# A change to a kernel

A Trainium2 kernel in Tile for eight cores. Each change is traced through the code before it is run; then its result is given, and at the end why.

## The inputs

From the reference program:

~~~python
kernel_name = 'mk_metaformer_d1_conv_nchw256_r4_e692e5'
~~~

The reference program's inputs, by name, type and shape, before any split over the cores:

~~~text
x: bfloat16 [16, 64, 32, 32]
L0_conv_w1: bfloat16 [64, 64, 2, 3]
L0_conv_gamma1: bfloat16 [64]
L0_conv_beta1: bfloat16 [64]
L0_conv_mean1: bfloat16 [64]
L0_conv_var1: bfloat16 [64]
L0_conv_w2: bfloat16 [64, 64, 2, 3]
L0_conv_gamma2: bfloat16 [64]
L0_conv_beta2: bfloat16 [64]
L0_conv_mean2: bfloat16 [64]
L0_conv_var2: bfloat16 [64]
L0_ffn_gate_w: bfloat16 [64, 16]
L0_ffn_gate_b: bfloat16 [16]
L0_ffn_w1: bfloat16 [16, 64, 128]
L0_ffn_w2: bfloat16 [16, 64, 128]
L0_ffn_w3: bfloat16 [16, 128, 64]
~~~

## The kernel

This version passes the check below.

~~~python
from concourse import bass, mybir, tile
from concourse.libnrt import PhysicalAddress, physical_to_logical_core_id
from concourse.masks import make_identity
from concourse.replica_groups import get_dma_mask_from_physical
BF = mybir.dt.bfloat16
F32 = mybir.dt.float32
ACT = mybir.ActivationFunctionType
OP = mybir.AluOpType
AX = mybir.AxisListType
NE = 16
NSEL = 4
YS = ()
TAPS = [(i, j) for i in range(2) for j in range(3)]
def input_shard_spec():
    return {"x": (("core_a", "core_b", "hbm"), None, None, None)}
def kernel(tc, ins, outs):
    nc = tc.nc
    out = outs[0][:]
    ins = {k: v[:] for k, v in ins.items()}
    mm = nc.tensor.matmul
    act = nc.scalar.activation
    V, G = nc.vector, nc.gpsimd
    with tc.sbuf_pool(name="const", bufs=1) as cp, \
         tc.sbuf_pool(name="work", bufs=1) as wp, \
         tc.sbuf_pool(name="stream", bufs=3) as sp, \
         tc.tile_pool(name="dram", bufs=1, space=bass.MemoryType.DRAM) as dp, \
         tc.psum_pool(name="psum", bufs=1) as pp, \
         tc.manual_schedule(engines={mybir.EngineType.PE, mybir.EngineType.Activation, mybir.EngineType.DVE}):
        def pair(name):
            return pp.tile([128, 2, 512], F32, name=name, tag="pair", bufs=2)
        def single(name):
            return pp.tile([128, 512], F32, name=name, tag="single", bufs=3)
        def accum(name):
            return pp.tile([128, 512], F32, name=name, tag="acc", bufs=1)
        x_sb = cp.tile([128, 1024], BF, name="x_sb")
        xv = ins["x"].rearrange("b c h w -> (b c) (h w)")
        wr = [cp.tile([64, 64, 6], BF, name=f"wraw{k}") for k in (1, 2)]
        bnv = [cp.tile([4, 64], BF, name=f"bnv{k}") for k in range(2)]
        nc.scalar.preload_act_table_set("natural_log_exp_and_others")
        nc.sync.dma_start(out=x_sb[:, 0:512], in_=xv[:, 0:512])
        nc.sync.dma_start(out=wr[0][:], in_=ins["L0_conv_w1"].rearrange("o i a b -> o i (a b)"))
        nc.sync.dma_start(out=x_sb[:, 512:1024], in_=xv[:, 512:1024])
        nc.sync.dma_start(out=wr[1][:], in_=ins["L0_conv_w2"].rearrange("o i a b -> o i (a b)"))
        ident = cp.tile([128, 128], BF, name="ident")
        with tc.manual_schedule(engines={mybir.EngineType.Pool}):
            make_identity(nc, ident[:])
            for k, nm in enumerate(("var1", "var2", "gamma1", "gamma2")):
                nc.gpsimd.dma_start(out=bnv[0][k:k + 1, :], in_=ins["L0_conv_" + nm].unsqueeze(0))
        for k, nm in enumerate(("beta1", "beta2", "mean1", "mean2")):
            nc.sync.dma_start(out=bnv[1][k:k + 1, :], in_=ins["L0_conv_" + nm].unsqueeze(0))
        gw = cp.tile([128, 2, NE], BF, name="gw")
        G.memset(gw[:], 0.0)
        for b in range(2):
            nc.sync.dma_start(out=gw[64 * b:64 * b + 64, b, :], in_=ins["L0_ffn_gate_w"])
        gbr = cp.tile([2, 8, NE], BF, name="gbr")
        w1 = cp.tile([128, NE, 128], BF, name="w1")
        w2 = cp.tile([128, NE, 128], BF, name="w2")
        w3 = cp.tile([128, NE, 64], BF, name="w3")
        zero = cp.tile([128, 512], BF, name="zero")
        V.memset(zero[:], 0.0)
        def keep_warm(n, cols=256):
            warm = single("warm")
            for _ in range(n):
                mm(warm[:, 0:cols], zero[:, 0:128], zero[:, 0:cols], start=True, stop=True)
        keep_warm(5, 512)
        J = cp.tile([128, 128], BF, name="J")
        V.memset(J[:], 0.0)
        V.memset(J[0:64, 0:64], 1.0 / 64)
        V.memset(J[64:128, 64:128], 1.0 / 64)
        eps6 = cp.tile([128, 1], F32, name="eps6")
        V.memset(eps6[:], 1e-6)
        eps5 = cp.tile([128, 1], F32, name="eps5")
        V.memset(eps5[:], 1e-5)
        Wb = [cp.tile([128, 6, 128], BF, name=f"Wb{k}") for k in range(2)]
        s_pad = cp.tile([128, 33, 34], BF, name="s_pad")
        a_pad = cp.tile([128, 33, 34], BF, name="a_pad")
        V.memset(s_pad[:, 32, :], 0.0)
        V.memset(s_pad[:, 0:32, 0:1], 0.0)
        V.memset(s_pad[:, 0:32, 33:34], 0.0)
        V.memset(Wb[0][0:64, :, 64:128], 0.0)
        V.memset(Wb[0][64:128, :, 0:64], 0.0)
        C = cp.tile([128, 128], BF, name="C")
        V.tensor_sub(C[:], ident[:], J[:])
        V.memset(a_pad[:, 32, :], 0.0)
        V.memset(a_pad[:, 0:32, 0:1], 0.0)
        V.memset(a_pad[:, 0:32, 33:34], 0.0)
        V.memset(Wb[1][0:64, :, 64:128], 0.0)
        V.memset(Wb[1][64:128, :, 0:64], 0.0)
        ones2 = cp.tile([2, 128], BF, name="ones2")
        V.memset(ones2[:], 1.0)
        tie = cp.tile([1, 8, NE], F32, name="tie")
        G.iota(tie[:], pattern=[[0, 8], [1, NE]], base=0, channel_multiplier=0, allow_small_or_imprecise_dtypes=True)
        tieb = cp.tile([1, 8, NE], BF, name="tieb")
        G.tensor_scalar(tieb[:], tie[:], -(2.0 ** -20), None, OP.mult)
        sel = cp.tile([128, NSEL, 4, 2, 64], BF, name="sel")
        for e in range(NSEL):
            G.tensor_copy(sel[:, e], ident[:, 8 * e:8 * e + 8].rearrange("p (b k) -> p k b", b=2)
                          .unsqueeze(3).to_broadcast([128, 4, 2, 64]))
        nc.sync.dma_start(out=gbr[1:2, :, :], in_=tieb[:])
        nc.sync.dma_start(out=gbr[0:1, :, :], in_=ins["L0_ffn_gate_b"].unsqueeze(0).unsqueeze(1).to_broadcast([1, 8, NE]))
        for b in range(2):
            nc.sync.dma_start(out=w1[64 * b:64 * b + 64, :, :], in_=ins["L0_ffn_w1"].rearrange("e d h -> d e h"))
        for b in range(2):
            nc.sync.dma_start(out=w2[64 * b:64 * b + 64, :, :], in_=ins["L0_ffn_w2"].rearrange("e d h -> d e h"))
        nc.sync.dma_start(out=w3[:], in_=ins["L0_ffn_w3"].rearrange("e h o -> h e o"))
        def cs(c):
            return slice(512 * c, 512 * c + 512)
        d = pair("d")
        ws, wt = {}, {}
        def wsign(k):
            ws[k] = wp.tile([64, 6, 64], BF, name=f"ws{k}")
            act(ws[k][:].rearrange("o t i -> o i t"), wr[k][:], ACT.Sign)
        def wtrans(k, rhs):
            wt[k] = single(f"wt{k}")
            for t in range(6):
                for b in range(2):
                    mm(wt[k][64 * b:64 * b + 64, 64 * t:64 * t + 64], ws[k][:, t, :], rhs, start=True, stop=True)
        def wevac(k):
            wv = wt[k][:, 0:384].rearrange("p (t o) -> p t o", o=64)
            V.tensor_copy(Wb[k][0:64, :, 0:64], wv[0:64])
            nc.scalar.copy(Wb[k][64:128, :, 64:128], wv[64:128])
        def centre(c):
            mm(d[:, c, :], C[:], x_sb[:, cs(c)], start=True, stop=True)
        def sgn(c):
            act(s_pad[:, 16 * c:16 * c + 16, 1:33], d[:, c, :].rearrange("p (h w) -> p h w", w=32), ACT.Sign)
        def conv(dst, W, src, r0, r1, taps=range(6), last=True):
            for k in taps:
                i, j = TAPS[k]
                mm(dst, W[:, k, :], src[:, r0 + i:r1 + i, j:j + 32], start=k == 0, stop=last and k == 5)
        def thr(r0, r1, src):
            V.tensor_scalar(a_pad[:, r0:r1, 1:33], src.rearrange("p (h w) -> p h w", w=32),
                            inv[:, 0:1], nb[:, 0:1], OP.mult, OP.is_gt)
        def square(src):
            q = sp.tile([128, 512], BF, name="dq", bufs=4)
            act(q[:], src, ACT.Square)
            return q
        def variance(q):
            v = single("var")
            mm(v[:], J[:], q[:], start=True, stop=True)
            return v
        def rstd(var, eps):
            ln = sp.tile([128, 512], F32, name="ln")
            rs = sp.tile([128, 512], F32, name="rs")
            act(ln[:], var[:], ACT.Ln, bias=eps[:])
            act(rs[:], ln[:], ACT.Exp, scale=-0.5)
            return rs
        y = wp.tile([128, 1024], BF, name="y")
        x1 = wp.tile([128, 1024], BF, name="x1")
        t = wp.tile([128, 1024], BF, name="t")
        wsign(0)
        centre(0)
        keep_warm(4, 128)
        sgn(0)
        wtrans(0, ident[0:64, 0:64])
        centre(1)
        keep_warm(6, 128)
        wevac(0)
        sgn(1)
        bnp = single("bnp")
        for b in range(2):
            mm(bnp[64 * b:64 * b + 64, 0:4], bnv[0][:], ident[0:4, 0:4], start=True, stop=True)
        lnv = wp.tile([128, 2], F32, name="lnv")
        rsv = wp.tile([128, 2], F32, name="rsv")
        act(lnv[:], bnp[:, 0:2], ACT.Ln, bias=eps5[:])
        act(rsv[:], lnv[:], ACT.Exp, scale=-0.5)
        wsign(1)
        inv = wp.tile([128, 2], F32, name="inv")
        nb = wp.tile([128, 2], F32, name="nb")
        dg = wp.tile([64, 64], BF, name="dg")
        b2 = wp.tile([128, 1], F32, name="b2")
        V.tensor_tensor(inv[:], bnp[:, 2:4], rsv[:], OP.mult)
        V.tensor_scalar(dg[:], ident[0:64, 0:64], inv[0:64, 1:2], None, OP.mult)
        q0 = square(d[:, 0, :])
        q1 = square(d[:, 1, :])
        c1 = pair("c1")
        conv(c1[:, 0, :], Wb[0], s_pad, 0, 16)
        bnq = single("bnq")
        for b in range(2):
            mm(bnq[64 * b:64 * b + 64, 0:4], bnv[1][:], ident[0:4, 0:4], start=True, stop=True)
        V.tensor_tensor(nb[:], bnq[:, 2:4], inv[:], OP.mult)
        V.tensor_tensor(nb[:], nb[:], bnq[:, 0:2], OP.subtract)
        V.tensor_scalar(b2[:], nb[:, 1:2], -1.0, None, OP.mult)
        row = bnq[:, 32:64]
        conv(row, Wb[0], s_pad, 16, 17)
        wtrans(1, dg[:])
        v0 = variance(q0)
        thr(0, 16, c1[:, 0, :])
        wevac(1)
        thr(16, 17, row)
        conv(c1[:, 1, :], Wb[0], s_pad, 16, 32)
        rs0 = rstd(v0, eps6)
        v1 = variance(q1)
        thr(17, 32, c1[:, 1, 32:512])
        V.tensor_tensor(y[:, cs(0)], d[:, 0, :], rs0[:], OP.mult)
        rs1 = rstd(v1, eps6)
        V.tensor_tensor(y[:, cs(1)], d[:, 1, :], rs1[:], OP.mult)
        z = [None, None]
        z[0] = single("z0")
        conv(z[0][:], Wb[1], a_pad, 0, 16, last=False)
        mm(z[0][:], ident[:], y[:, cs(0)], start=False, stop=True)
        d2 = pair("d2")
        z[1] = single("z1")
        def relu(c):
            r = sp.tile([128, 512], BF, name="r")
            act(r[:], z[c][:], ACT.Relu, bias=b2[:])
            return r
        def residual(c, r):
            V.tensor_tensor(x1[:, cs(c)], x_sb[:, cs(c)], r[:], OP.add)
        r0 = relu(0)
        conv(z[1][:], Wb[1], a_pad, 16, 32, taps=range(4), last=False)
        residual(0, r0)
        mm(d2[:, 0, :], C[:], x1[:, cs(0)], start=True, stop=True)
        q0 = square(d2[:, 0, :])
        conv(z[1][:], Wb[1], a_pad, 16, 32, taps=range(4, 6), last=False)
        v0 = variance(q0)
        mm(z[1][:], ident[:], y[:, cs(1)], start=False, stop=True)
        rs0 = rstd(v0, eps5)
        V.tensor_tensor(t[:, cs(0)], d2[:, 0, :], rs0[:], OP.mult)
        r1 = relu(1)
        residual(1, r1)
        keep_warm(4, 512)
        GBs = []
        gp = []
        def gate_logits(c):
            p = accum(f"gate{c}")
            lp = p[:, 0:128]
            mm(lp, ones2[:], gbr[:].rearrange("p k e -> p (k e)"), start=True, stop=False)
            for k in range(4):
                mm(lp[:, 32 * k:32 * k + 32], t[:, 512 * c + 128 * k:512 * c + 128 * k + 128],
                   gw[:].rearrange("p b e -> p (b e)"), start=False, stop=k == 3)
            gp.append(p)
            return lp.rearrange("p (q e) -> p q e", e=NE)
        G2 = [{}, {}]
        def gate_top2(c, L):
            sh = [128, 8, NE]
            g = G2[c]
            for nm in ("oh0", "oh1", "L2", "S", "D"):
                g[nm] = wp.tile(sh, F32, name=f"{nm}{c}")
            for nm in ("m1", "m2"):
                g[nm] = wp.tile([128, 8, 1], F32, name=f"{nm}{c}")
            g["dl"] = wp.tile([128, 8], F32, name=f"dl{c}")
            g["th"] = wp.tile([128, 8], F32, name=f"th{c}")
            V.reduce_max(g["m1"][:, :, 0], L, axis=AX.X)
            V.tensor_tensor(g["oh0"][:], L, g["m1"][:].to_broadcast(sh), OP.is_equal)
            V.scalar_tensor_tensor(g["L2"][:], g["oh0"][:], -1e30, L, OP.mult, OP.add)
            V.reduce_max(g["m2"][:, :, 0], g["L2"][:], axis=AX.X)
            V.tensor_tensor(g["dl"][:], g["m1"][:].rearrange("p q o -> p (q o)"),
                            g["m2"][:].rearrange("p q o -> p (q o)"), OP.subtract)
        def gate_act(c):
            g = G2[c]
            if c == 0:
                act(g["th"][:], g["dl"][:], ACT.Exp, scale=-1.0)
            else:
                act(g["th"][:], g["dl"][:], ACT.Tanh, scale=0.5)
        def gate_hot(c):
            g = G2[c]
            V.tensor_tensor(g["oh1"][:], g["L2"][:], g["m2"][:].to_broadcast([128, 8, NE]), OP.is_equal)
            if c == 0:
                g["S"] = g["oh1"]
            else:
                V.tensor_tensor(g["S"][:], g["oh0"][:], g["oh1"][:], OP.add)
            V.tensor_tensor(g["D"][:], g["oh0"][:], g["oh1"][:], OP.subtract)
        def gate_mix(c):
            g = G2[c]
            th = g["th"]
            if c == 0:
                V.tensor_scalar(th[:], th[:], 1.0, None, OP.add)
                V.reciprocal(th[:], th[:])
            Gt = wp.tile([128, NE, 8], BF, name=f"Gt{c}")
            Dv = g["D"][:]
            V.tensor_tensor(Dv, Dv, th[:].unsqueeze(2).to_broadcast([128, 8, NE]), OP.mult)
            V.tensor_tensor(Gt[:].rearrange("p e (b k) -> p k b e", b=2), Dv.rearrange("p (k b) e -> p k b e", b=2),
                            g["S"][:].rearrange("p (k b) e -> p k b e", b=2), OP.add)
            g["Gt"] = Gt
        def gate_out(c):
            g = gp[c][:, 128:256]
            mm(g, G2[c]["Gt"][:].rearrange("p e q -> p (e q)"), ident[:], start=True, stop=True)
            GT = wp.tile([128, 128], BF, name=f"GT{c}")
            nc.scalar.copy(GT[:], g)
            gd = dp.tile([128, 128], BF, name=f"gd{c}")
            nc.sync.dma_start(out=gd[:], in_=GT[:])
            GB = wp.tile([128, NE, 512], BF, name=f"GB{c}")
            gv = gd[:].rearrange("(e b k) f -> b e (k f)", b=2, k=4)
            cuts = (NSEL, 8, 12, 16) if c == 0 else (0, 4, 8, 12, 16)
            for e0, e1 in zip(cuts[:-1], cuts[1:]):
                for b in range(2):
                    nc.sync.dma_start(out=GB[64 * b:64 * b + 64, e0:e1, :],
                                      in_=gv[b, e0:e1, :].unsqueeze(0).to_broadcast([64, e1 - e0, 512]))
            GBs.append(GB)
            return GT
        def gate_sel(e, GT):
            gs = single("gsel")
            for k in range(4):
                mm(gs[:, 128 * k:128 * k + 128], sel[:, e, k].rearrange("p b c -> p (b c)"), GT[:], start=True, stop=True)
            return gs
        Sm, Hm, Te = {}, {}, {}
        accs = {}
        def up1(c, e):
            s = sp.tile([128, 2, 512], BF, name="s", bufs=7)
            ps = [single("h1") for _ in range(2)]
            for b in range(2):
                mm(ps[b][:], w1[64 * b:64 * b + 64, e, :], t[64 * b:64 * b + 64, cs(c)], start=True, stop=True)
            for b in range(2):
                act(s[:, b, :], ps[b][:], ACT.Silu)
            Sm[c, e] = s
        def gated(c, e, eng=G, gate=None):
            te = sp.tile([128, 512], BF, name="te", bufs=8)
            eng.tensor_tensor(te[:], t[:, cs(c)], GBs[c][:, e, :] if gate is None else gate[:], OP.mult)
            Te[c, e] = te
        H2 = {}
        def up2(c, e):
            p = pair("h2")
            te = Te[c, e]
            for b in range(2):
                mm(p[:, b, :], w2[64 * b:64 * b + 64, e, :], te[64 * b:64 * b + 64, :], start=True, stop=True)
            if e in YS:
                yb = sp.tile([128, 2, 512], BF, name="yb", bufs=2)
                nc.scalar.copy(yb[:], p[:])
                p = yb
            H2[c, e] = p
        def prod(c, e):
            h = sp.tile([128, 2, 512], BF, name="h", bufs=7)
            V.tensor_tensor(h[:], H2[c, e][:], Sm[c, e][:], OP.mult)
            Hm[c, e] = h
        def down(c, e):
            if c not in accs:
                accs[c] = accum("acc")
            for b in range(2):
                mm(accs[c][64 * b:64 * b + 64, :], w3[:, e, :], Hm[c, e][:, b, :], start=e == 0, stop=e == NE - 1)
        def down2(c, e):
            down(c, e)
            down(c, e + 1)
        ov = out.rearrange("(r b) c h w -> (b c) r (h w)", b=2)
        def send_to_rank0(c, parts):
            n = 512 // parts
            mine = [wp.tile([128, n], BF, name=f"mine{c}{q}") for q in range(parts)]
            at = [slice(512 * c + n * q, 512 * c + n * q + n) for q in range(parts)]
            for q in range(parts):
                V.scalar_tensor_tensor(mine[q][:], accs[c][:, n * q:n * q + n], 1.0 if c == 0 else 0.5, x1[:, at[q]], OP.mult, OP.add)
            ev = inbox
            with tc.collective(replica_groups=[list(range(8))], shared_outs=[v[:] for v in ev], sems=parts) as cc:
                for arm in tc.SwitchCoreId([mybir.EngineType.Pool]):
                    phys = int(arm) % 128
                    rank = arm.logical % 8
                    chip = {physical_to_logical_core_id(p, arm.node_id_4) % 8: p for p in range(phys - phys % 8, phys - phys % 8 + 8)}
                    if rank == 0:
                        inc = sum(bin(get_dma_mask_from_physical(chip[r], phys)).count("1") for r in range(1, 8))
                        cc.wait_entry_barrier(synchronizes=[v[:] for v in ev])
                        for q in range(parts):
                            cc.wait_inc(cc.sems[q], inc, acquire=[ev[q][:]])
                    else:
                        to = PhysicalAddress.from_phys(chip[0], node_id=arm.node_id_4)
                        for q in range(parts):
                            cc.remote_dma(ev[q][:, rank, :], mine[q][:], remote_sem=cc.sems[q], pid=to.pnc, routing_id=to.rid,
                                          dma_engine_mask=get_dma_mask_from_physical(phys, chip[0]))
            for q in range(parts):
                nc.sync.dma_start(out=ov[:, 0:1, at[q]], in_=mine[q][:].unsqueeze(1))
                nc.sync.dma_start(out=ov[:, 1:8, at[q]], in_=ev[q][:, 1:8, :])
        def finish(c, parts):
            n = 512 // parts
            mine = [wp.tile([128, n], BF, name=f"mine{c}{q}") for q in range(parts)]
            ev = [wp.tile([128, 8, n], BF, name=f"every{c}{q}") for q in range(parts)]
            at = [slice(512 * c + n * q, 512 * c + n * q + n) for q in range(parts)]
            for q in range(parts):
                V.scalar_tensor_tensor(mine[q][:], accs[c][:, n * q:n * q + n], 1.0 if c == 0 else 0.5, x1[:, at[q]], OP.mult, OP.add)
            with tc.collective(replica_groups=[list(range(8))], shared_outs=[v[:] for v in ev], sems=parts) as cc:
                for q in range(parts):
                    cc.remote_dma_broadcast_einops(ev[q][:], mine[q][:], remote_sem=cc.sems[q], repeat="R p f -> S p R f")
                for q in range(parts):
                    cc.wait_inc(cc.sems[q], 16, acquire=[ev[q][:]])
                    nc.sync.dma_start(out=ov[:, :, at[q]], in_=ev[q][:])
        inbox = [wp.tile([128, 8, 256], BF, name=f"inbox{q}") for q in range(2)]
        for v in inbox:
            G.memset(v[:], 0.0)
        L0 = gate_logits(0)
        mm(d2[:, 1, :], C[:], x1[:, cs(1)], start=True, stop=True)
        keep_warm(4, 512)
        q1 = square(d2[:, 1, :])
        v1 = variance(q1)
        keep_warm(6, 512)
        gate_top2(0, L0)
        gate_act(0)
        ln1 = sp.tile([128, 512], F32, name="ln")
        rs1 = sp.tile([128, 512], F32, name="rs")
        act(ln1[:], v1[:], ACT.Ln, bias=eps5[:])
        act(rs1[:], ln1[:], ACT.Exp, scale=-0.5)
        gate_hot(0)
        gate_mix(0)
        GT = gate_out(0)
        nc.scalar.preload_act_table_set("silu_and_others")
        V.tensor_tensor(t[:, cs(1)], d2[:, 1, :], rs1[:], OP.mult)
        gs = [gate_sel(e, GT) for e in range(2)]
        gated(0, 0, V, gs[0])
        gated(0, 1, V, gs[1])
        up1(0, 0)
        L1 = gate_logits(1)
        up2(0, 0)
        for e in range(2, NSEL):
            g = gate_sel(e, GT)
            nc.scalar.copy(GBs[0][:, e, :], g[:])
        gate_top2(1, L1)
        up1(0, 1)
        gate_act(1)
        up1(0, 2)
        for e in range(2, 5):
            gated(0, e)
        seq = [(c, e) for c in range(2) for e in range(NE)]
        N = len(seq)
        for n in range(N):
            if n + 5 < N:
                gated(*seq[n + 5])
            if n + 1 < N:
                up2(*seq[n + 1])
            prod(*seq[n])
            if n == 0:
                gate_hot(1)
                gate_mix(1)
            if n == 1:
                gate_out(1)
            if n >= 2:
                down(*seq[n - 2])
            if n + 3 < N:
                up1(*seq[n + 3])
            if n >= 2 and seq[n - 2] == (0, NE - 1):
                finish(0, 1)
        down2(*seq[N - 2])
        send_to_rank0(1, 2)
~~~

## The check

Each version is built for the chip and then run in the instruction-level simulator with its race detector on. The run must end, and the outputs must be finite and agree with the reference within bounds. A version can fail by a data race, a semaphore race, a deadlock, NaN or inf, wrong values, a read of memory that it has not written, or a refusal by the build. The simulator fills memory that was never written with NaN and refuses most reads of bytes that still belong to an earlier tile. Tile gives a tile its slot at its first write; tiles of one tag take their slots in the order in which the code first writes them, while other ready work may be reordered; a deadlock over slots is found when the kernel is built. The race detector takes semaphore waits and drains, with what follows from them, as order. Queue order serves between TensorE's matmuls and transposes, except in the row-tile case below; on another engine it does not order a compute instruction's write after an earlier compute instruction's read, whatever the distance. It also counts as data races, when nothing orders them, two engines on one PSUM bank and 32-partition quadrant, reads included; two matmuls from different row tiles of one tiling mode into one bank and quadrant; and two Pool instructions in which different Q7 cores both read or both write the same 16 partitions, the cores being counted from each operand's start partition. A wait on an engine's compute instruction covers its earlier compute instructions. Most reads of SBUF or PSUM bytes last written under another tensor's name are refused, padding included.

## Change 1, to the kernel above

~~~diff
--- before.py
+++ after.py
@@ -40,14 +40,14 @@
         nc.sync.dma_start(out=x_sb[:, 0:512], in_=xv[:, 0:512])
         nc.sync.dma_start(out=wr[0][:], in_=ins["L0_conv_w1"].rearrange("o i a b -> o i (a b)"))
         nc.sync.dma_start(out=x_sb[:, 512:1024], in_=xv[:, 512:1024])
+        for k, nm in enumerate(("var1", "var2", "gamma1", "gamma2")):
+            nc.sync.dma_start(out=bnv[0][k:k + 1, :], in_=ins["L0_conv_" + nm].unsqueeze(0))
         nc.sync.dma_start(out=wr[1][:], in_=ins["L0_conv_w2"].rearrange("o i a b -> o i (a b)"))
         ident = cp.tile([128, 128], BF, name="ident")
         with tc.manual_schedule(engines={mybir.EngineType.Pool}):
             make_identity(nc, ident[:])
-            for k, nm in enumerate(("var1", "var2", "gamma1", "gamma2")):
-                nc.gpsimd.dma_start(out=bnv[0][k:k + 1, :], in_=ins["L0_conv_" + nm].unsqueeze(0))
-        for k, nm in enumerate(("beta1", "beta2", "mean1", "mean2")):
-            nc.sync.dma_start(out=bnv[1][k:k + 1, :], in_=ins["L0_conv_" + nm].unsqueeze(0))
+            for k, nm in enumerate(("beta1", "beta2", "mean1", "mean2")):
+                nc.gpsimd.dma_start(out=bnv[1][k:k + 1, :], in_=ins["L0_conv_" + nm].unsqueeze(0))
         gw = cp.tile([128, 2, NE], BF, name="gw")
         G.memset(gw[:], 0.0)
         for b in range(2):
@@ -62,7 +62,8 @@
             warm = single("warm")
             for _ in range(n):
                 mm(warm[:, 0:cols], zero[:, 0:128], zero[:, 0:cols], start=True, stop=True)
-        keep_warm(5, 512)
+        keep_warm(4, 512)
+        keep_warm(1, 128)
         J = cp.tile([128, 128], BF, name="J")
         V.memset(J[:], 0.0)
         V.memset(J[0:64, 0:64], 1.0 / 64)
@@ -71,21 +72,19 @@
         V.memset(eps6[:], 1e-6)
         eps5 = cp.tile([128, 1], F32, name="eps5")
         V.memset(eps5[:], 1e-5)
-        Wb = [cp.tile([128, 6, 128], BF, name=f"Wb{k}") for k in range(2)]
+        Wb = [cp.tile([128, 6, 64], BF, name=f"Wb{k}") for k in range(2)]
         s_pad = cp.tile([128, 33, 34], BF, name="s_pad")
         a_pad = cp.tile([128, 33, 34], BF, name="a_pad")
         V.memset(s_pad[:, 32, :], 0.0)
         V.memset(s_pad[:, 0:32, 0:1], 0.0)
         V.memset(s_pad[:, 0:32, 33:34], 0.0)
-        V.memset(Wb[0][0:64, :, 64:128], 0.0)
-        V.memset(Wb[0][64:128, :, 0:64], 0.0)
         C = cp.tile([128, 128], BF, name="C")
         V.tensor_sub(C[:], ident[:], J[:])
         V.memset(a_pad[:, 32, :], 0.0)
         V.memset(a_pad[:, 0:32, 0:1], 0.0)
         V.memset(a_pad[:, 0:32, 33:34], 0.0)
-        V.memset(Wb[1][0:64, :, 64:128], 0.0)
-        V.memset(Wb[1][64:128, :, 0:64], 0.0)
+        ident2 = cp.tile([128, 128], BF, name="ident2")
+        V.tensor_scalar(ident2[:], ident[:], 2.0, None, OP.mult)
         ones2 = cp.tile([2, 128], BF, name="ones2")
         V.memset(ones2[:], 1.0)
         tie = cp.tile([1, 8, NE], F32, name="tie")
@@ -105,28 +104,34 @@
         nc.sync.dma_start(out=w3[:], in_=ins["L0_ffn_w3"].rearrange("e h o -> h e o"))
         def cs(c):
             return slice(512 * c, 512 * c + 512)
-        d = pair("d")
+        d = [pair(f"d{c}")[:, 0, :] for c in range(2)]
         ws, wt = {}, {}
         def wsign(k):
             ws[k] = wp.tile([64, 6, 64], BF, name=f"ws{k}")
             act(ws[k][:].rearrange("o t i -> o i t"), wr[k][:], ACT.Sign)
         def wtrans(k, rhs):
-            wt[k] = single(f"wt{k}")
+            if k not in wt:
+                wt[k] = single(f"wt{k}")
             for t in range(6):
                 for b in range(2):
                     mm(wt[k][64 * b:64 * b + 64, 64 * t:64 * t + 64], ws[k][:, t, :], rhs, start=True, stop=True)
         def wevac(k):
             wv = wt[k][:, 0:384].rearrange("p (t o) -> p t o", o=64)
-            V.tensor_copy(Wb[k][0:64, :, 0:64], wv[0:64])
-            nc.scalar.copy(Wb[k][64:128, :, 64:128], wv[64:128])
+            nc.scalar.copy(Wb[k][:], wv)
+        def add_y(c):
+            for b in range(2):
+                p = slice(64 * b, 64 * b + 64)
+                mm(z[c][p, :], ident[p, p], y[p, cs(c)], start=False, stop=True)
         def centre(c):
-            mm(d[:, c, :], C[:], x_sb[:, cs(c)], start=True, stop=True)
+            mm(d[c], C[:], x_sb[:, cs(c)], start=True, stop=True)
         def sgn(c):
-            act(s_pad[:, 16 * c:16 * c + 16, 1:33], d[:, c, :].rearrange("p (h w) -> p h w", w=32), ACT.Sign)
+            act(s_pad[:, 16 * c:16 * c + 16, 1:33], d[c].rearrange("p (h w) -> p h w", w=32), ACT.Sign)
         def conv(dst, W, src, r0, r1, taps=range(6), last=True):
             for k in taps:
                 i, j = TAPS[k]
-                mm(dst, W[:, k, :], src[:, r0 + i:r1 + i, j:j + 32], start=k == 0, stop=last and k == 5)
+                for b in range(2):
+                    p = slice(64 * b, 64 * b + 64)
+                    mm(dst[p], W[p, k, :], src[p, r0 + i:r1 + i, j:j + 32], start=k == 0, stop=last and k == 5)
         def thr(r0, r1, src):
             V.tensor_scalar(a_pad[:, r0:r1, 1:33], src.rearrange("p (h w) -> p h w", w=32),
                             inv[:, 0:1], nb[:, 0:1], OP.mult, OP.is_gt)
@@ -153,53 +158,54 @@
         sgn(0)
         wtrans(0, ident[0:64, 0:64])
         centre(1)
-        keep_warm(6, 128)
         wevac(0)
+        keep_warm(4, 128)
         sgn(1)
-        bnp = single("bnp")
-        for b in range(2):
-            mm(bnp[64 * b:64 * b + 64, 0:4], bnv[0][:], ident[0:4, 0:4], start=True, stop=True)
+        q0 = square(d[0])
         lnv = wp.tile([128, 2], F32, name="lnv")
         rsv = wp.tile([128, 2], F32, name="rsv")
-        act(lnv[:], bnp[:, 0:2], ACT.Ln, bias=eps5[:])
-        act(rsv[:], lnv[:], ACT.Exp, scale=-0.5)
-        wsign(1)
         inv = wp.tile([128, 2], F32, name="inv")
         nb = wp.tile([128, 2], F32, name="nb")
         dg = wp.tile([64, 64], BF, name="dg")
         b2 = wp.tile([128, 1], F32, name="b2")
+        bnp = single("bnp")
+        c1 = [accum("c1a"), single("c1b")]
+        def bn_rows(k):
+            for b in range(2):
+                mm(bnp[64 * b:64 * b + 64, 4 * k:4 * k + 4], bnv[k][:], ident[0:4, 0:4], start=True, stop=True)
+        conv(c1[0][:], Wb[0], s_pad, 0, 16, taps=range(2))
+        bn_rows(0)
+        bn_rows(1)
+        act(lnv[:], bnp[:, 0:2], ACT.Ln, bias=eps5[:])
+        act(rsv[:], lnv[:], ACT.Exp, scale=-0.5)
         V.tensor_tensor(inv[:], bnp[:, 2:4], rsv[:], OP.mult)
         V.tensor_scalar(dg[:], ident[0:64, 0:64], inv[0:64, 1:2], None, OP.mult)
-        q0 = square(d[:, 0, :])
-        q1 = square(d[:, 1, :])
-        c1 = pair("c1")
-        conv(c1[:, 0, :], Wb[0], s_pad, 0, 16)
-        bnq = single("bnq")
-        for b in range(2):
-            mm(bnq[64 * b:64 * b + 64, 0:4], bnv[1][:], ident[0:4, 0:4], start=True, stop=True)
-        V.tensor_tensor(nb[:], bnq[:, 2:4], inv[:], OP.mult)
-        V.tensor_tensor(nb[:], nb[:], bnq[:, 0:2], OP.subtract)
+        wsign(1)
+        V.tensor_tensor(nb[:], bnp[:, 6:8], inv[:], OP.mult)
+        V.tensor_tensor(nb[:], nb[:], bnp[:, 4:6], OP.subtract)
         V.tensor_scalar(b2[:], nb[:, 1:2], -1.0, None, OP.mult)
-        row = bnq[:, 32:64]
+        q1 = square(d[1])
+        conv(c1[0][:], Wb[0], s_pad, 0, 16, taps=range(2, 6))
+        wt[1] = single("wt1")
+        row = wt[1][:, 384:416]
         conv(row, Wb[0], s_pad, 16, 17)
         wtrans(1, dg[:])
         v0 = variance(q0)
-        thr(0, 16, c1[:, 0, :])
+        thr(0, 16, c1[0][:])
         wevac(1)
         thr(16, 17, row)
-        conv(c1[:, 1, :], Wb[0], s_pad, 16, 32)
+        conv(c1[1][:], Wb[0], s_pad, 16, 32, taps=range(2))
         rs0 = rstd(v0, eps6)
-        v1 = variance(q1)
-        thr(17, 32, c1[:, 1, 32:512])
-        V.tensor_tensor(y[:, cs(0)], d[:, 0, :], rs0[:], OP.mult)
-        rs1 = rstd(v1, eps6)
-        V.tensor_tensor(y[:, cs(1)], d[:, 1, :], rs1[:], OP.mult)
+        V.tensor_tensor(y[:, cs(0)], d[0], rs0[:], OP.mult)
         z = [None, None]
         z[0] = single("z0")
-        conv(z[0][:], Wb[1], a_pad, 0, 16, last=False)
-        mm(z[0][:], ident[:], y[:, cs(0)], start=False, stop=True)
-        d2 = pair("d2")
-        z[1] = single("z1")
+        conv(z[0][:], Wb[1], a_pad, 0, 16, taps=range(3), last=False)
+        v1 = variance(q1)
+        conv(z[0][:], Wb[1], a_pad, 0, 16, taps=range(3, 6), last=False)
+        rs1 = rstd(v1, eps6)
+        add_y(0)
+        conv(c1[1][:], Wb[0], s_pad, 16, 32, taps=range(2, 6))
+        d2 = [pair(f"d2{c}")[:, 0, :] for c in range(2)]
         def relu(c):
             r = sp.tile([128, 512], BF, name="r")
             act(r[:], z[c][:], ACT.Relu, bias=b2[:])
@@ -207,18 +213,20 @@
         def residual(c, r):
             V.tensor_tensor(x1[:, cs(c)], x_sb[:, cs(c)], r[:], OP.add)
         r0 = relu(0)
-        conv(z[1][:], Wb[1], a_pad, 16, 32, taps=range(4), last=False)
         residual(0, r0)
-        mm(d2[:, 0, :], C[:], x1[:, cs(0)], start=True, stop=True)
-        q0 = square(d2[:, 0, :])
-        conv(z[1][:], Wb[1], a_pad, 16, 32, taps=range(4, 6), last=False)
+        thr(17, 32, c1[1][:, 32:512])
+        V.tensor_tensor(y[:, cs(1)], d[1], rs1[:], OP.mult)
+        mm(d2[0], C[:], x1[:, cs(0)], start=True, stop=True)
+        q0 = square(d2[0])
+        z[1] = single("z1")
+        conv(z[1][:], Wb[1], a_pad, 16, 32, taps=range(1), last=False)
         v0 = variance(q0)
-        mm(z[1][:], ident[:], y[:, cs(1)], start=False, stop=True)
+        conv(z[1][:], Wb[1], a_pad, 16, 32, taps=range(1, 6), last=False)
+        add_y(1)
         rs0 = rstd(v0, eps5)
-        V.tensor_tensor(t[:, cs(0)], d2[:, 0, :], rs0[:], OP.mult)
+        V.tensor_tensor(t[:, cs(0)], d2[0], rs0[:], OP.mult)
         r1 = relu(1)
         residual(1, r1)
-        keep_warm(4, 512)
         GBs = []
         gp = []
         def gate_logits(c):
@@ -231,7 +239,7 @@
             gp.append(p)
             return lp.rearrange("p (q e) -> p q e", e=NE)
         G2 = [{}, {}]
-        def gate_top2(c, L):
+        def gate_steps(c, L):
             sh = [128, 8, NE]
             g = G2[c]
             for nm in ("oh0", "oh1", "L2", "S", "D"):
@@ -239,44 +247,49 @@
             for nm in ("m1", "m2"):
                 g[nm] = wp.tile([128, 8, 1], F32, name=f"{nm}{c}")
             g["dl"] = wp.tile([128, 8], F32, name=f"dl{c}")
-            g["th"] = wp.tile([128, 8], F32, name=f"th{c}")
+            th = wp.tile([128, 8], F32, name=f"th{c}")
             V.reduce_max(g["m1"][:, :, 0], L, axis=AX.X)
+            yield
             V.tensor_tensor(g["oh0"][:], L, g["m1"][:].to_broadcast(sh), OP.is_equal)
+            yield
             V.scalar_tensor_tensor(g["L2"][:], g["oh0"][:], -1e30, L, OP.mult, OP.add)
+            yield
             V.reduce_max(g["m2"][:, :, 0], g["L2"][:], axis=AX.X)
+            yield
             V.tensor_tensor(g["dl"][:], g["m1"][:].rearrange("p q o -> p (q o)"),
                             g["m2"][:].rearrange("p q o -> p (q o)"), OP.subtract)
-        def gate_act(c):
-            g = G2[c]
             if c == 0:
-                act(g["th"][:], g["dl"][:], ACT.Exp, scale=-1.0)
+                act(th[:], g["dl"][:], ACT.Exp, scale=-1.0)
             else:
-                act(g["th"][:], g["dl"][:], ACT.Tanh, scale=0.5)
-        def gate_hot(c):
-            g = G2[c]
-            V.tensor_tensor(g["oh1"][:], g["L2"][:], g["m2"][:].to_broadcast([128, 8, NE]), OP.is_equal)
+                act(th[:], g["dl"][:], ACT.Tanh, scale=0.5)
+            V.tensor_tensor(g["oh1"][:], g["L2"][:], g["m2"][:].to_broadcast(sh), OP.is_equal)
+            yield
             if c == 0:
                 g["S"] = g["oh1"]
             else:
                 V.tensor_tensor(g["S"][:], g["oh0"][:], g["oh1"][:], OP.add)
             V.tensor_tensor(g["D"][:], g["oh0"][:], g["oh1"][:], OP.subtract)
-        def gate_mix(c):
-            g = G2[c]
-            th = g["th"]
+            yield
             if c == 0:
                 V.tensor_scalar(th[:], th[:], 1.0, None, OP.add)
                 V.reciprocal(th[:], th[:])
             Gt = wp.tile([128, NE, 8], BF, name=f"Gt{c}")
             Dv = g["D"][:]
             V.tensor_tensor(Dv, Dv, th[:].unsqueeze(2).to_broadcast([128, 8, NE]), OP.mult)
+            yield
             V.tensor_tensor(Gt[:].rearrange("p e (b k) -> p k b e", b=2), Dv.rearrange("p (k b) e -> p k b e", b=2),
                             g["S"][:].rearrange("p (k b) e -> p k b e", b=2), OP.add)
             g["Gt"] = Gt
+            yield
+            g["GT"] = gate_out(c)
         def gate_out(c):
             g = gp[c][:, 128:256]
             mm(g, G2[c]["Gt"][:].rearrange("p e q -> p (e q)"), ident[:], start=True, stop=True)
             GT = wp.tile([128, 128], BF, name=f"GT{c}")
-            nc.scalar.copy(GT[:], g)
+            if c == 0:
+                V.tensor_copy(GT[:], g)
+            else:
+                nc.scalar.copy(GT[:], g)
             gd = dp.tile([128, 128], BF, name=f"gd{c}")
             nc.sync.dma_start(out=gd[:], in_=GT[:])
             GB = wp.tile([128, NE, 512], BF, name=f"GB{c}")
@@ -288,55 +301,55 @@
                                       in_=gv[b, e0:e1, :].unsqueeze(0).to_broadcast([64, e1 - e0, 512]))
             GBs.append(GB)
             return GT
-        def gate_sel(e, GT):
-            gs = single("gsel")
+        def gate_sel(e, GT, gs):
             for k in range(4):
                 mm(gs[:, 128 * k:128 * k + 128], sel[:, e, k].rearrange("p b c -> p (b c)"), GT[:], start=True, stop=True)
-            return gs
         Sm, Hm, Te = {}, {}, {}
         accs = {}
-        def up1(c, e):
-            s = sp.tile([128, 2, 512], BF, name="s", bufs=7)
+        def up1(c, e, lo=0, hi=512):
+            s = sp.tile([128, 2, 512], BF, name="s", bufs=7)[:, :, 0:hi - lo]
             ps = [single("h1") for _ in range(2)]
             for b in range(2):
-                mm(ps[b][:], w1[64 * b:64 * b + 64, e, :], t[64 * b:64 * b + 64, cs(c)], start=True, stop=True)
-            for b in range(2):
-                act(s[:, b, :], ps[b][:], ACT.Silu)
-            Sm[c, e] = s
+                mm(ps[b][:, 0:hi - lo], w1[64 * b:64 * b + 64, e, :], t[64 * b:64 * b + 64, 512 * c + lo:512 * c + hi], start=True, stop=True)
+            for b in range(2):
+                act(s[:, b, :], ps[b][:, 0:hi - lo], ACT.Silu)
+            Sm[c, e, lo] = s
         def gated(c, e, eng=G, gate=None):
             te = sp.tile([128, 512], BF, name="te", bufs=8)
-            eng.tensor_tensor(te[:], t[:, cs(c)], GBs[c][:, e, :] if gate is None else gate[:], OP.mult)
+            eng.tensor_tensor(te[:], t[:, cs(c)], GBs[c][:, e, :] if gate is None else gate, OP.mult)
             Te[c, e] = te
         H2 = {}
-        def up2(c, e):
-            p = pair("h2")
+        def up2(c, e, lo=0, hi=512):
+            p = pair("h2")[:, :, 0:hi - lo]
             te = Te[c, e]
             for b in range(2):
-                mm(p[:, b, :], w2[64 * b:64 * b + 64, e, :], te[64 * b:64 * b + 64, :], start=True, stop=True)
-            if e in YS:
-                yb = sp.tile([128, 2, 512], BF, name="yb", bufs=2)
-                nc.scalar.copy(yb[:], p[:])
-                p = yb
-            H2[c, e] = p
-        def prod(c, e):
-            h = sp.tile([128, 2, 512], BF, name="h", bufs=7)
-            V.tensor_tensor(h[:], H2[c, e][:], Sm[c, e][:], OP.mult)
-            Hm[c, e] = h
-        def down(c, e):
-            if c not in accs:
-                accs[c] = accum("acc")
-            for b in range(2):
-                mm(accs[c][64 * b:64 * b + 64, :], w3[:, e, :], Hm[c, e][:, b, :], start=e == 0, stop=e == NE - 1)
-        def down2(c, e):
-            down(c, e)
-            down(c, e + 1)
+                mm(p[:, b, :], w2[64 * b:64 * b + 64, e, :], te[64 * b:64 * b + 64, lo:hi], start=True, stop=True)
+            H2[c, e, lo] = p
+        def prod(c, e, lo=0, hi=512):
+            h = sp.tile([128, 2, 512], BF, name="h", bufs=7)[:, :, 0:hi - lo]
+            V.tensor_tensor(h, H2[c, e, lo], Sm[c, e, lo], OP.mult)
+            Hm[c, e, lo] = h
+        SPLIT = 3
+        part = wp.tile([128, 512], F32, name="part")
+        def down(c, e, lo=0, hi=512):
+            half = hi - lo < 512
+            key = (c, half)
+            if key not in accs:
+                accs[key] = accum("acc")
+                if c == 1 and not half:
+                    mm(accs[key][:], ident2[:], x1[:, cs(1)], start=True, stop=False)
+            for b in range(2):
+                mm(accs[key][64 * b:64 * b + 64, lo:hi], w3[:, e, :], Hm[c, e, lo][:, b, :],
+                   start=e == 0 and c == 0 or half and e == NE - SPLIT, stop=e == NE - 1 or c == 1 and e == NE - SPLIT - 1)
+            if c == 1 and e == NE - SPLIT - 1:
+                act(part[:], accs[key][:], ACT.Copy, scale=0.5)
         ov = out.rearrange("(r b) c h w -> (b c) r (h w)", b=2)
-        def send_to_rank0(c, parts):
-            n = 512 // parts
-            mine = [wp.tile([128, n], BF, name=f"mine{c}{q}") for q in range(parts)]
-            at = [slice(512 * c + n * q, 512 * c + n * q + n) for q in range(parts)]
-            for q in range(parts):
-                V.scalar_tensor_tensor(mine[q][:], accs[c][:, n * q:n * q + n], 1.0 if c == 0 else 0.5, x1[:, at[q]], OP.mult, OP.add)
+        at = [slice(512 + 256 * q, 768 + 256 * q) for q in range(2)]
+        mine = [wp.tile([128, 256], BF, name=f"mine1{q}") for q in range(2)]
+        def combine(q):
+            V.scalar_tensor_tensor(mine[q][:], accs[1, True][:, 256 * q:256 * q + 256], 0.5, part[:, 256 * q:256 * q + 256], OP.mult, OP.add)
+        def send_to_rank0():
+            parts = 2
             ev = inbox
             with tc.collective(replica_groups=[list(range(8))], shared_outs=[v[:] for v in ev], sems=parts) as cc:
                 for arm in tc.SwitchCoreId([mybir.EngineType.Pool]):
@@ -362,7 +375,7 @@
             ev = [wp.tile([128, 8, n], BF, name=f"every{c}{q}") for q in range(parts)]
             at = [slice(512 * c + n * q, 512 * c + n * q + n) for q in range(parts)]
             for q in range(parts):
-                V.scalar_tensor_tensor(mine[q][:], accs[c][:, n * q:n * q + n], 1.0 if c == 0 else 0.5, x1[:, at[q]], OP.mult, OP.add)
+                V.scalar_tensor_tensor(mine[q][:], accs[c, False][:, n * q:n * q + n], 1.0 if c == 0 else 0.5, x1[:, at[q]], OP.mult, OP.add)
             with tc.collective(replica_groups=[list(range(8))], shared_outs=[v[:] for v in ev], sems=parts) as cc:
                 for q in range(parts):
                     cc.remote_dma_broadcast_einops(ev[q][:], mine[q][:], remote_sem=cc.sems[q], repeat="R p f -> S p R f")
@@ -373,55 +386,63 @@
         for v in inbox:
             G.memset(v[:], 0.0)
         L0 = gate_logits(0)
-        mm(d2[:, 1, :], C[:], x1[:, cs(1)], start=True, stop=True)
+        mm(d2[1], C[:], x1[:, cs(1)], start=True, stop=True)
         keep_warm(4, 512)
-        q1 = square(d2[:, 1, :])
+        q1 = square(d2[1])
         v1 = variance(q1)
-        keep_warm(6, 512)
-        gate_top2(0, L0)
-        gate_act(0)
+        steps = gate_steps(0, L0)
+        for _ in range(5):
+            next(steps)
         ln1 = sp.tile([128, 512], F32, name="ln")
         rs1 = sp.tile([128, 512], F32, name="rs")
         act(ln1[:], v1[:], ACT.Ln, bias=eps5[:])
         act(rs1[:], ln1[:], ACT.Exp, scale=-0.5)
-        gate_hot(0)
-        gate_mix(0)
-        GT = gate_out(0)
+        keep_warm(4, 512)
         nc.scalar.preload_act_table_set("silu_and_others")
-        V.tensor_tensor(t[:, cs(1)], d2[:, 1, :], rs1[:], OP.mult)
-        gs = [gate_sel(e, GT) for e in range(2)]
-        gated(0, 0, V, gs[0])
-        gated(0, 1, V, gs[1])
+        for _ in steps:
+            pass
+        GT = G2[0]["GT"]
+        V.tensor_tensor(t[:, cs(1)], d2[1], rs1[:], OP.mult)
         up1(0, 0)
+        gs = pair("gsel")
+        for e in range(2):
+            gate_sel(e, GT, gs[:, e, :])
+        for e in range(2):
+            gated(0, e, V, gs[:, e, :])
+        g2 = single("gsel2")
+        gate_sel(2, GT, g2[:])
+        nc.scalar.copy(GBs[0][:, 2, :], g2[:])
+        up2(0, 0)
+        up1(0, 1)
+        g3 = single("gsel3")
+        gate_sel(3, GT, g3[:])
+        nc.scalar.copy(GBs[0][:, 3, :], g3[:])
+        up2(0, 1)
         L1 = gate_logits(1)
-        up2(0, 0)
-        for e in range(2, NSEL):
-            g = gate_sel(e, GT)
-            nc.scalar.copy(GBs[0][:, e, :], g[:])
-        gate_top2(1, L1)
-        up1(0, 1)
-        gate_act(1)
         up1(0, 2)
         for e in range(2, 5):
             gated(0, e)
-        seq = [(c, e) for c in range(2) for e in range(NE)]
+        steps = gate_steps(1, L1)
+        seq = [(c, e, 0, 512) for c in range(2) for e in range(NE)][:2 * NE - SPLIT]
+        seq += [(1, e, lo, lo + 256) for lo in (0, 256) for e in range(NE - SPLIT, NE)]
         N = len(seq)
-        for n in range(N):
-            if n + 5 < N:
-                gated(*seq[n + 5])
-            if n + 1 < N:
+        todo = [(c, e) for c in range(2) for e in range(NE)][5:]
+        for n in range(N + 2):
+            if todo:
+                gated(*todo.pop(0))
+            if 2 <= n + 1 < N:
                 up2(*seq[n + 1])
-            prod(*seq[n])
-            if n == 0:
-                gate_hot(1)
-                gate_mix(1)
-            if n == 1:
-                gate_out(1)
+            if n < N:
+                prod(*seq[n])
+            if n >= 1:
+                next(steps, None)
             if n >= 2:
-                down(*seq[n - 2])
+                c, e, lo, hi = seq[n - 2]
+                down(c, e, lo, hi)
+                if c == 1 and e == NE - 1:
+                    combine(lo // 256)
             if n + 3 < N:
                 up1(*seq[n + 3])
-            if n >= 2 and seq[n - 2] == (0, NE - 1):
+            if n >= 2 and seq[n - 2][:2] == (0, NE - 1):
                 finish(0, 1)
-        down2(*seq[N - 2])
-        send_to_rank0(1, 2)
+        send_to_rank0()
~~~

### Trace

1. The hunks in the diff's order.
   - The loads of `bnv[0]` move to `nc.sync` and those of `bnv[1]` to `nc.gpsimd`.
   - `keep_warm(5, 512)` becomes 4 at 512 and 1 at 128.
   - `Wb` shrinks to [128, 6, 64], and its four zero memsets go.
   - `ident2` (2·I) is new.
   - `d`, `d2` become two `pair` tiles each, with only half 0 used.
   - `wevac` is one ScalarE copy, `add_y` is new, and `conv` splits into two 64-row matmuls.
   - `bnp` holds both batches of rows. `c1` becomes `accum("c1a")` and `single("c1b")`. `row` moves into `wt[1][:, 384:416]`. The conv order is rearranged.
   - `gate_top2`/`gate_act`/`gate_hot`/`gate_mix` become a generator, `gate_steps`, that ends in `gate_out`.
   - `gate_sel` writes a given tile. `up1`, `up2`, `prod` and `down` take `lo`, `hi`. The keys of `accs` gain `half`, and `part`, `combine` are new.
   - `send_to_rank0` loses its arguments. The main loop has N + 2 trips, `todo` and `next(steps, None)`.

2. Do the moved loads still write what is read? `bnv[0]` rows 0–3 are var1, var2, gamma1, gamma2, and `bnv[1]` rows are beta1, beta2, mean1, mean2. `bn_rows(0)` fills columns 0:4 and `bn_rows(1)` columns 4:8. The readers take 0:2, 2:4, 6:8 (mean) and 4:6 (beta), which is right.

3. Is `Wb` fully written without the memsets? `nc.scalar.copy(Wb[k][:], wv)` covers 128 partitions × 6 × 64, and `wv` is the [128, 6, 64] view of columns 0:384. The conv reads `W[p, k, :]`, which is inside. No unwritten byte is left.

4. Does the split conv put two row tiles on one bank and quadrant? For b=0 the rows and the outputs are 0–63. For b=1 they are 64–127. Inside one conv the quadrants are disjoint, and the `start` of each b clears only its own quadrants. `add_y` uses the same pairing, so z closes.

5. What of `row`, which shares a bank with `wtrans(1)`? `conv(row, Wb[0], s_pad, 16, 17)` ends with b=1: row tile 64, output partitions 64–127. Then `wtrans(1, dg[:])` runs `ws[k][:, t, :]`, whose 64 rows start at partition 0, into `wt[k][64 * b:64 * b + 64, ...]`. Its b=1 matmul is row tile 0 on quadrants 2 and 3 of the same bank.
   - Both matmuls have 64 rows and 64 columns, so the tiling mode is one.
   - The inputs of `wtrans(1)` are `dg` (VectorE) and `ws[1]` (ScalarE), and neither depends on `conv(row)`. So only queue order stands between the two writes, and the check does not accept that across row tiles.
   - The Trainium skill's PSUM page says that software must order TensorE writes of different row tiles into one bank.
   - This is a data race that would show in the run.

6. Slots of `pair` (2 buffers): d0 and d1 take both. d2[0] needs d0, last read by the VectorE product into `y[:, cs(0)]`, which is earlier and needs only `rs0`. d2[1] needs d1, whose reader `y[:, cs(1)]` needs `rs1`. All of their PE inputs were issued before. This closes.

7. Slots of `single` (3 buffers) by first write: `bnp`, `wt1`, v0, `c1b`, `z0`, v1, `z1`.
   - `c1b` needs `bnp` free, and its last readers are the `nb` lines.
   - `z0` and v1 take the slots of `wt1` and v0, freed by `wevac(1)`, `thr(16, 17, row)` and the Ln of `rstd(v0, eps6)`.
   - `z1` comes after `relu(0)` and the Ln on v1. No PE instruction waits on a later one here.

8. Slots of `acc` (`bufs=1`) by first write: `c1a`, `gate0`, `gate1`, then the `acc` of `down(0, 0)`. `c1a` is freed by `thr(0, 16, c1[0][:])`, before `gate_logits(0)`. `gate0` is last touched in `gate_out(0)`: the matmul into `gp[c][:, 128:256]` and `V.tensor_copy(GT[:], g)`. The loop `for _ in steps: pass` exhausts that generator before `L1 = gate_logits(1)`. So `gate1` gets the slot.

9. When is `gate1` done? `steps = gate_steps(1, L1)` is not advanced before the main loop. Its yields follow m1, oh0, L2, m2, oh1, D, the product into Dv, and Gt: eight yields. The ninth `next` runs `g["GT"] = gate_out(c)`. The loop has `if n >= 1: next(steps, None)`, one call per trip:
   - n=0: no call.
   - n=1: m1. n=2: oh0. n=3: L2, the last read of the logits.
   - n=5: dl, Tanh, oh1.
   - n=8: Gt.
   - n=9: `gate_out(1)`, whose matmul writes and whose ScalarE copy reads columns 128:256 of `gate1`.

10. When does the next `acc` tile want the slot? At n=2, `c, e, lo, hi = seq[0]` gives `down(0, 0, 0, 512)`. The key (0, False) is not in `accs`, so `accs[key] = accum("acc")` is made and its matmul is the first write. `gate1` is still live: it has a matmul writing it seven trips later, and a release depends on all accessors.
   - Could PE run `gate_out(1)` first? PE is among the engines of `tc.manual_schedule`, so its instructions stay in code order. `down(0, 0)` of n=2 stands before the `gate_out(1)` matmul of n=9.
   - The first waits for the slot, the slot waits for the second, and the second waits behind the first on PE. That is a cycle.
   - Before the change `if n == 1: gate_out(1)` ran ahead of `if n >= 2: down(...)`, and that order had kept the slot free.

11. Could two buffers exist? `accum` is unchanged: `tag="acc", bufs=1`. PSUM is 4 banks for `pair`, 3 for `single` and 1 for `acc`, all 8. No spare slot is available.

12. The remaining places, briefly. `todo` starts at index 5, so `gated(1, 0)` comes at n=11, after `GBs.append` at n=9. `ident2` adds 2·x1, and the 0.5 scale in `part` brings it to x1 + acc/2, which is right. The half tiles sum the last three experts, which `combine` adds at 0.5. `combine(0)` reads columns 0:256 before columns 256:512 are started. The second `start` clears bits only, not data, and no group of the first half is open. These values hold.

13. Weighing. The row-tile race of step 5 needs a run. The slot cycle of step 10 does not depend on timing and is met when the schedule is built, so it comes first. The forecast is a deadlock over the one `acc` slot, between `down(0, 0)` and `gate_out(1)`.

Verdict before the run: it deadlocks (chance of passing: 3 in 100).

### Result

The version deadlocked.

~~~text
concourse.bass_interp.DeadlockException: Deadlock detected!
Tile acc_544 (needed by I-545, InstMatmult from kernel.py::342) is waiting for a slot of tag 'acc' (without tag= or offset=, a tile's tag is its name) of pool 'psum' (bufs=1); all of that tag's slots are held by gate1_482.
Tile te_625 (needed by I-626, InstTensorTensor from kernel.py::319) is waiting for a slot of tag 'te' (without tag= or offset=, a tile's tag is its name) of pool 'stream' (bufs=8); all of that tag's slots are held by te_499, te_501, te_512, te_536, te_554, te_571, te_588, te_607.
If the tiles on a line above must be live at the same time, raise bufs= for their tag or give some of them another tag.
Core 0, ins I-546, InstMatmult from kernel.py::342 deadlocked waiting for instruction I-545, InstMatmult from kernel.py::342 to start in instruction I-546
Core 0, ins I-550, InstMatmult from kernel.py::313 deadlocked waiting for instruction I-546, InstMatmult from kernel.py::342 to start in instruction I-550
Core 0, ins I-551, InstMatmult from kernel.py::313 deadlocked waiting for instruction I-550, InstMatmult from kernel.py::313 to start in instruction I-551
Core 0, ins I-552, InstActivation from kernel.py::315 deadlocked waiting for instruction I-550, InstMatmult from kernel.py::313 to complete in instruction I-552
Core 0, ins I-553, InstActivation from kernel.py::315 deadlocked waiting for instruction I-551, InstMatmult from kernel.py::313 to complete in instruction I-553
Core 0, ins I-553, InstActivation from kernel.py::315 deadlocked waiting for instruction I-552, InstActivation from kernel.py::315 to start in instruction I-553
Core 0, ins I-557, InstMatmult from kernel.py::326 deadlocked waiting for instruction I-551, InstMatmult from kernel.py::313 to start in instruction I-557
Core 0, ins I-558, InstMatmult from kernel.py::326 deadlocked waiting for instruction I-557, InstMatmult from kernel.py::326 to start in instruction I-558
[cut]
~~~

## Trying a fix

Step 10 holds: `acc_544`, needed by I-545 in `down(0, 0)`, waits for `gate1_482`, which `gate_out(1)` still uses. A repair must end `gate1` at its `L2` read, before that matmul. Step 5's row-tile hazard is mended too: `row` leaves the `wt1` bank.

~~~diff
--- before.py
+++ after.py
@@ -187,6 +187,5 @@
         q1 = square(d[1])
         conv(c1[0][:], Wb[0], s_pad, 0, 16, taps=range(2, 6))
-        wt[1] = single("wt1")
-        row = wt[1][:, 384:416]
+        row = c1[1][:, 0:32]
         conv(row, Wb[0], s_pad, 16, 17)
         wtrans(1, dg[:])
@@ -284,5 +283,5 @@
             g["GT"] = gate_out(c)
         def gate_out(c):
-            g = gp[c][:, 128:256]
+            g = single("gout")[:, 0:128]
             mm(g, G2[c]["Gt"][:].rearrange("p e q -> p (e q)"), ident[:], start=True, stop=True)
             GT = wp.tile([128, 128], BF, name=f"GT{c}")
@@ -435,6 +434,5 @@
             if n < N:
                 prod(*seq[n])
-            if n >= 1:
-                next(steps, None)
+            next(steps, None)
             if n >= 2:
                 c, e, lo, hi = seq[n - 2]
~~~

`L2` now comes at n=2 ahead of `down(0, 0)`, and `gate_out(1)` at n=8 uses a `single` slot, so `acc` is free in time. `row` and `c1[1]` pair the same row tiles with the same quadrants. The new risk is the order of the three `single` slots: `c1b` now precedes `wt1`, and v0 waits for the `nb` lines, which come earlier. The `te` wait should go with the stalled matmuls. An unseen race in the new code remains possible. Chance of passing: 80 in 100.

The patched version passed the check.

The run confirms that the build closes and the check passes; the patched version was not run on a chip. It cures the slot cycle. "A repair must end `gate1` at its `L2` read, before that matmul" is too strong: running `gate_out(1)` before `down(0, 0)` would also do. With `gate_out` moved to a `single` slot, the `L2` read could also have stayed at n=3. On VectorE it stands behind `prod(0, 3)`, whose `up2(0, 3)` matmuls PE reaches before `down(0, 0)`, so that read closes no cycle. Given up: one trip's delay of the gate steps, and `conv(c1[1][:], ...)` now waits for `thr(16, 17, row)`. No hunk was tested alone.

## Why change 1 failed

No access to a tile of a tag with `bufs=1` may stand behind the first write of the tag's next tile on an engine kept in code order, or need work that stands behind it there. Here the matmul of `gate_out(1)` stands behind it on PE, and the ScalarE copy needs that matmul. The rule follows from `accum` and `tc.manual_schedule`, and the message bears it out. In the first kernel `if n == 1: gate_out(1)` came before the first `down`, which protected the slot. The `te` line is a consequence: Pool fills the eight buffers while the `up2` matmuls that would free them wait on PE.

The trace in hindsight. Steps 8 to 11 decided it, steps 9 and 10 above all: eight yields, the first `next` at n=1, `gate_out(1)` at n=9, `down(0, 0)` at n=2, seven trips earlier, and 4 + 3 + 1 = 8 banks all hold on a recount.

Step 5's race stays open: the failing build gave no program to run, so it is likely but unproven. The patched version does not have it. `row = c1[1][:, 0:32]` leaves `wtrans(1)` alone in `wt1`, and `conv` puts each row tile on the same quadrants for `row` and for `c1[1]`.

To carry over. When work on a one-buffer tile is spread over loop trips by a generator, count the yields to its last access. Compare that trip with the first write of the next tile of the same tag. A later trip closes a cycle where the access, or work that it needs, is behind that write on an engine kept in code order.
